# A change to a kernel

A Trainium2 kernel in raw Bass. Each change is traced through the code before it is run; then its result is given, and at the end why.

## The inputs

From the reference program:

~~~python
kernel_name = 'mk_recurrent_d4_jaxref_r8_4d6f2a'
~~~

The reference program's inputs, by name, type and shape:

~~~text
L0_attn_x: float32 [16, 256, 128]
L0_attn_Wq: float32 [128, 512]
L0_attn_Wk: float32 [128, 512]
L0_attn_Wv: float32 [128, 512]
L0_attn_betas: float32 [1, 8, 1, 64]
L0_attn_Wo: float32 [512, 128]
L0_ffn_W_fc: float32 [512, 128]
L0_ffn_ln_w: float32 [512]
L0_ffn_ln_b: float32 [512]
L0_ffn_W_proj: float32 [128, 512]
L1_attn_W_qkv: float32 [128, 384]
L1_attn_b_qkv: float32 [384]
L1_attn_W_proj: float32 [128, 128]
L1_attn_b_proj: float32 [128]
L1_ffn_router_kernel_DE: float32 [128, 8]
L1_ffn_kernel_gating_EDF: float32 [8, 128, 256]
L1_ffn_kernel_up_EDF: float32 [8, 128, 256]
L1_ffn_kernel_down_EFD: float32 [8, 256, 128]
L2_attn_Wq: float32 [128, 128]
L2_attn_bq: float32 [128]
L2_attn_Wk: float32 [128, 128]
L2_attn_bk: float32 [128]
L2_attn_Wv: float32 [128, 128]
L2_attn_bv: float32 [128]
L2_attn_Wo: float32 [128, 128]
L2_attn_bo: float32 [128]
L2_attn_beta: float32 [1]
L2_ffn_wg: float32 [128, 8]
L2_ffn_w1: float32 [8, 128, 512]
L2_ffn_b1: float32 [8, 512]
L2_ffn_w2: float32 [8, 512, 128]
L2_ffn_b2: float32 [8, 128]
L3_attn_in_proj_w: float32 [512, 128]
L3_attn_conv_w: float32 [256, 4]
L3_attn_conv_b: float32 [256]
L3_attn_x_proj_w: float32 [96, 256]
L3_attn_dt_proj_w: float32 [256, 64]
L3_attn_dt_proj_b: float32 [256]
L3_attn_A_log: float32 [256, 16]
L3_attn_D: float32 [256]
L3_attn_out_proj_w: float32 [128, 256]
L3_ffn_Wq: float32 [128, 128]
L3_ffn_bq: float32 [128]
L3_ffn_Wk: float32 [128, 128]
L3_ffn_bk: float32 [128]
L3_ffn_Wv: float32 [128, 128]
L3_ffn_bv: float32 [128]
L3_ffn_Wo: float32 [128, 128]
L3_ffn_bo: float32 [128]
L3_ffn_Wg: float32 [128, 8]
L3_ffn_bg: float32 [8]
L3_ffn_W1: float32 [8, 128, 512]
L3_ffn_b1: float32 [8, 512]
L3_ffn_W2: float32 [8, 512, 128]
L3_ffn_b2: float32 [8, 128]
L3_ffn_g1: float32 [128]
L3_ffn_be1: float32 [128]
L3_ffn_g2: float32 [128]
L3_ffn_be2: float32 [128]
~~~

## The kernel

This version passes the check below. Parts that the changes do not touch are left out, as marked.

~~~python
from contextlib import ExitStack
import concourse.bass as bass
from concourse import mybir
ALU = mybir.AluOpType
ACT = mybir.ActivationFunctionType
AX = mybir.AxisListType.X
F32 = mybir.dt.float32
P = 128
NSEQ, T, D = 16, 256, 128
TILES = T // P
LN_EPS = 1e-5
LAYERS = 4
# ... lines 13 to 19 left out
ROWS = 32
GR = ROWS // HD1
def later(n):
    return not isinstance(n, int) or n > 0
def bcast(ap, n):
    return ap.unsqueeze(2).to_broadcast([ap.shape[0], ap.shape[1], n])
class Core:
    pass
def layer_norm_buffers(nc, ctx, c):
    c.stats = ctx.enter_context(nc.sbuf_tensor("ln_stats", [P, TILES, 6], F32))
    c.meanvar = ctx.enter_context(nc.sbuf_tensor("ln_meanvar", [P, TILES, 2], F32))
    c.var_eps = ctx.enter_context(nc.sbuf_tensor("ln_var_eps", [P, TILES], F32))
    c.rstd = ctx.enter_context(nc.sbuf_tensor("ln_rstd", [P, TILES], F32))
    c.minus_half = ctx.enter_context(nc.sbuf_tensor("minus_half", [P, 8], F32))
    c.xn = ctx.enter_context(nc.sbuf_tensor("xn", [P, TILES, D], F32))
    c.xnT = ctx.enter_context(nc.sbuf_tensor("xnT", [P, T], F32))
# ... lines 36 to 38 left out
    before = nc.snapshot_sems()
# ... lines 40 to 44 left out
        self.var_ready = sem(name + "_var_ready")
# ... lines 46 to 64 left out
        done = nc.vector.tensor_scalar(c.xn[:, a, :], c.x[:, 2 * m + a, :], c.meanvar[:, a, 0:1],
                                       c.rstd[:, a:a + 1], ALU.subtract, ALU.mult)
# ... lines 67 to 70 left out
        done = nc.tensor.transpose(bank[:, a * P:(a + 1) * P], c.xn[:, a, :], c.ident[:, :])
# ... lines 72 to 76 left out
E2, F2 = 8, 512
CAP2 = NSEQ * T // E2
# ... lines 79 to 82 left out
SG = 4
class RouteBuffers:
    def __init__(self, sb, sem):
        self.logits = sb("r_logits", [P, TILES, 8])
        self.most = sb("r_most", [P, TILES])
        self.total = sb("r_total", [P, TILES])
        self.recip = sb("r_recip", [P, TILES])
        self.probs = sb("r_probs", [P, TILES, 8])
        self.best = sb("r_best", [P, TILES, 8])
        self.index = sb("r_index", [P, TILES, 8], mybir.dt.uint32)
        self.place = sb("r_place", [P, TILES, 8])
        self.shifted = sem("r_shifted")
        self.exped = sem("r_exped")
def route_shift(nc, r, bank_cols, bank_read, bias=None):
    v = nc.vector
    if bias is None:
        v.tensor_copy(r.logits[:, :, :], bank_cols).then_inc(bank_read, 1)
    else:
        v.tensor_tensor(r.logits[:, :, :], bank_cols, bias, ALU.add).then_inc(bank_read, 1)
    v.drain()
    v.tensor_reduce(r.most[:, :], r.logits[:, :, :], AX, ALU.max)
    v.drain()
    v.tensor_tensor(r.logits[:, :, :], r.logits[:, :, :], bcast(r.most[:, :], 8), ALU.subtract)\
        .then_inc(r.shifted, 1)
def route_exp(nc, r, n):
    nc.scalar.wait_ge(r.shifted, n + 1)
    nc.scalar.activation(r.logits[:, :, :], r.logits[:, :, :], ACT.Exp).then_inc(r.exped, 1)
def route_best(nc, r, n):
    v = nc.vector
    v.wait_ge(r.exped, n + 1)
    v.tensor_reduce(r.total[:, :], r.logits[:, :, :], AX, ALU.add)
    v.drain()
    v.reciprocal(r.recip[:, :], r.total[:, :])
    v.drain()
    v.tensor_tensor(r.probs[:, :, :], r.logits[:, :, :], bcast(r.recip[:, :], 8), ALU.mult)
    v.drain()
    for a in range(TILES):
        v.max(r.best[:, a, :], r.probs[:, a, :])
    v.drain()
    for a in range(TILES):
        v.max_index(r.index[:, a, :], r.best[:, a, :], r.probs[:, a, :])
    v.drain()
    v.tensor_copy(r.place[:, :, :], r.index[:, :, :])
# ... lines 126 to 133 left out
def setup(nc, ctx, ctx01, A, c):
    def sb_all(name, shape):
        return ctx.enter_context(nc.sbuf_tensor(name, shape, F32))
    def sb(name, shape):
        return ctx01.enter_context(nc.sbuf_tensor(name, shape, F32))
    layer_norm_buffers(nc, ctx, c)
    c.x = sb_all("x", [P, TILES * (NSEQ + 1), D])
    c.ident = sb_all("ident", [P, P])
    c.iota8 = sb_all("iota8", [P, 8])
# ... lines 143 to 149 left out
    c.same_head = sb_all("same_head", [P, 3, P])
    c.until = sb_all("until", [P, P])
# ... lines 152 to 154 left out
    c.w2_loaded = ctx.enter_context(nc.semaphore("w2_loaded"))
# ... lines 156 to 158 left out
    c.gate = sb("gate", [P, H0 * DK0])
# ... lines 160 to 178 left out
    c.x2_zeroed = ctx.enter_context(nc.semaphore("x2_zeroed"))
# ... lines 180 to 185 left out
    with ExitStack() as tmp:
        wfc = tmp.enter_context(nc.sbuf_tensor("wfc", [P, F0 // P, D], F32))
        wproj = tmp.enter_context(nc.sbuf_tensor("wproj", [P, F0], F32))
        ones = tmp.enter_context(nc.sbuf_tensor("ones", [P, P], F32))
# ... lines 190 to 195 left out
        def _(sp):
# ... lines 197 to 199 left out
            sp.dma_start(c.x[:, 0:TILES * NSEQ, :], x_rows).then_inc(c.x_loaded, 16)
# ... lines 201 to 216 left out
            for name in ("Wq", "Wk", "Wv", "Wo"):
                sp.dma_start(c.w2[name][:, :], A["L2_attn_" + name]).then_inc(c.w2_loaded, 16)
            for name in ("bq", "bk", "bv", "bo"):
                sp.dma_start(c.w2[name][:, :], A["L2_attn_" + name].partition_broadcast(P)).then_inc(c.w2_loaded, 16)
            for dst, src in (
                    (c.beta[:, :], A["L2_attn_beta"].partition_broadcast(P)),
                    (c.same_head[:, :, :], A["const_same_head"]), (c.until[:, :], A["const_until"]),
                    (c.wg2[:, :], A["L2_ffn_wg"]),
                    (c.w12[:, :, :], A["L2_ffn_w1"].rearrange("e d f -> d e f")),
                    (c.b12[:, :, :], A["L2_ffn_b1"].rearrange("e (k p) -> p e k", p=P)),
                    (c.w22[:, :, :, :], A["L2_ffn_w2"].rearrange("e (k p) d -> p e k d", p=P))):
                with nc.allow_non_contiguous_dma("the columns of b1 are small"):
                    sp.dma_start(dst, src).then_inc(c.w2_loaded, 16)
            sp.wait_ge(zeros_made, 1)
            sp.dma_start(c.x2_sorted.rearrange("(t p) d -> p t d", p=P),
                         c.x[:, TILES * NSEQ:TILES * NSEQ + 1, :].to_broadcast([P, TILES * NSEQ + TILES, D])).then_inc(c.x2_zeroed, 16)
            sp.dma_start(c.y2_sorted[TRASH2:, :].rearrange("(a p) d -> p a d", p=P), c.x[:, TILES * NSEQ:, :]).then_inc(c.w2_loaded, 16)
        @block.scalar
        def _(act):
            betas = A["L0_attn_betas"].rearrange("a h b v -> (a b) (h v)")
            act.dma_start(c.gate[:, :], betas[0].partition_broadcast(P)).then_inc(gate_ready, 16)
            with nc.allow_non_contiguous_dma("two small columns"):
# ... lines 239 to 241 left out
            nc.scalar.activation(c.gate[:, :], c.gate[:, :], ACT.Sigmoid).then_inc(gate_ready, 1)
        @block.gpsimd
        def _(pool):
            nc.gpsimd.memset(c.minus_half[:, :], -0.5)
            nc.gpsimd.memset(c.x[:, TILES * NSEQ:, :], 0.0)
# ... lines 247 to 286 left out
        def _(pe):
            pe.wait_ge(consts_made, 1)
            pe.wait_ge(abs_sums, 1)
            nc.tensor.matmul(bank[2][:, 0:2], ones[:, :], sums[:, :], start=True, stop=True).then_inc(totals, 1)
# ... lines 291 to 295 left out
def layer0(nc, c):
    with ExitStack() as ctx:
        def sb(name, shape):
            return ctx.enter_context(nc.sbuf_tensor("a0_" + name, shape, F32))
        def sem(name):
            return layer_semaphore(nc, "l0_" + name)
        bank = [ctx.enter_context(nc.psum_tensor(f"l0_bank{i}", [P, 512], F32)) for i in range(8)]
        qk = sb("qk", [P, NCH0, 2, T])
# ... lines 304 to 307 left out
        AG = TILES * H0 // 2
        top = sb("top", [P, 2, AG])
        shifted = sb("shifted", [P, 2, AG, SEG])
        recip = sb("recip", [P, TILES, H0])
        total = sb("total", [P, AG, 2])
        probsT = sb("probsT", [P, 2, AG, P])
        memT = sb("memT", [P, 2, 3 * P])
        rden = sb("rden", [P, TILES, HALF0])
        part = sb("part", [P, TILES, HALF0, DK0])
        part2 = sb("part2", [P, TILES, HALF0, DK0])
        att = sb("att", [P, TILES, H0 * DK0])
# ... lines 319 to 353 left out
        def _(pe):
            pe.sem_inc(free[1], 1)
            for i in (2, 3, 4, 5, 6, 7):
                pe.sem_inc(free[i], 1)
            norm_transpose(nc, c, s, 0, bank[0])
            with pe.Fori(0, NSEQ) as n:
# ... lines 360 to 381 left out
                for odd in range(2):
                    rows = slice(DK0 * odd, DK0 * odd + DK0)
# ... lines 384 to 392 left out
                def memory_scores(hd):
                    b = 4 + hd % 2
                    pe.wait_ge(free[b], PER45 * n + hd // 2 + 1)
                    rows = slice(DK0 * (hd % 2), DK0 * (hd % 2) + DK0)
# ... lines 397 to 464 left out
        def _(act):
            norm_copy(nc, c, s, 0, bank[0], free[0])
            with act.Fori(0, NSEQ) as n:
# ... lines 468 to 481 left out
                for a in range(TILES):
                    act.wait_ge(shifted_ready, TILES * n + a + 2)
                    rows = shifted[:, a, :, :].rearrange("p h k -> p (h k)")
# ... lines 485 to 635 left out
def layer1(nc, c):
    with ExitStack() as ctx:
        def sb(name, shape, dtype=F32):
            return ctx.enter_context(nc.sbuf_tensor("b1_" + name, shape, dtype))
        def sem(name):
            return layer_semaphore(nc, "l1_" + name)
# ... lines 642 to 645 left out
        RP = 4
# ... lines 647 to 656 left out
        total = sb("total", [P, TILES, H1])
        recip = sb("recip", [P, TILES, H1])
# ... lines 659 to 685 left out
        logits_in_psum = sem("logits_in_psum")
# ... lines 687 to 717 left out
            def route(m):
                pe.wait_ge(read[2], PERB * m + 1)
                for a in range(TILES):
                    done = nc.tensor.matmul(bank[2][:, a * E1:(a + 1) * E1], c.xnT[:, a * P:(a + 1) * P],
                                            c.router1[:, :], start=True, stop=True)
                done.then_inc(logits_in_psum, 1)
# ... lines 724 to 808 left out
        def _(act):
            act.wait_ge(zeroed, 1)
            norm_copy(nc, c, s, 0, bank[5], read[5])
            with act.Fori(0, NSEQ) as n:
# ... lines 813 to 816 left out
                def exp_scores(h):
                    act.wait_ge(read[1 + h % 2], PERB * n + h // 2 + 3)
                    for a, cols in enumerate((slice(0, P), slice(P, 3 * P))):
                        done = nc.scalar.activation(neg[:, h % RP, cols], neg[:, h % RP, cols], ACT.Exp,
                                                    bias=nmax[:, h % RP, a:a + 1], scale=-1.0,
# ... lines 822 to 833 left out
                def copy_kT(g):
                    rows = slice(ROWS * g, ROWS * (g + 1))
                    return nc.scalar.activation(kT[rows, g, :], bank[0][rows, T:2 * T], ACT.Copy).then_inc(turned, 1)
# ... lines 837 to 842 left out
                for k in range(H1 + 2):
# ... lines 844 to 847 left out
                    if k == 0:
                        act.wait_ge(diff_ready, n + 1)
                        nc.scalar.activation(ediff[:, :], diff[:, :], ACT.Exp).then_inc(ediff_ready, 1)
# ... lines 851 to 855 left out
                nc.scalar.activation(th_z[:, :, :], acc[:, :, :], ACT.Tanh, scale=0.5).then_inc(th_z_ready, 1)
                act.wait_ge(yT_in_psum, n + 1)
                nc.scalar.activation(yT[:, :], bank[0][:, 0:T], ACT.Copy).then_inc(read[0], 1)
# ... lines 859 to 864 left out
        def _(dve):
# ... lines 866 to 869 left out
            def take_qkv(m):
# ... lines 871 to 875 left out
                dve.wait_ge(logits_in_psum, m + 1)
# ... lines 877 to 896 left out
            with dve.Fori(0, NSEQ) as n:
# ... lines 898 to 918 left out
                def accumulate(e):
                    dve.wait_ge(down_in_psum, E1 * n + e + 1)
                    for a in range(TILES):
                        rows = bank[7][:, a * D:(a + 1) * D]
# ... lines 923 to 973 left out
                nc.vector.tensor_tensor(y[:, :, :].rearrange("p a (h v) -> p (a h) v", v=HD1),
                                        bank[0][:, 0:TILES * D].rearrange("p (g v) -> p g v", v=HD1),
                                        bcast(recip[:, :, :].rearrange("p a h -> p (a h)"), HD1), ALU.mult)\
# ... lines 977 to 981 left out
                nc.vector.tensor_tensor(s_out[:, :, :], bank[0][:, 0:TILES * D].rearrange("p (a d) -> p a d", d=D),
                                        c.bproj1[:, :].unsqueeze(1).to_broadcast([P, TILES, D]), ALU.add)\
                    .then_inc(read[0], 1)
                rotate(1)
                dve.wait_ge(th_z_ready, n + 1)
                close_layer(nc, c, n, s_out[:, :, :], acc[:, :, :], th_z[:, :, :], u[:, :, :])
TRASH2 = NSEQ * T
TPB = 256
def l2_memory(nc, ctx, c):
    NTK = TILES * NSEQ
    c.s_all2 = ctx.enter_context(nc.sbuf_tensor("l2_s_all", [P, NTK, D], F32))
    c.b22 = ctx.enter_context(nc.sbuf_tensor("l2_b22", [P, E2, D], F32))
    c.b22_loaded = ctx.enter_context(nc.semaphore("b22_loaded"))
    c.gate_all2 = ctx.enter_context(nc.sbuf_tensor("l2_gate_all", [P, NTK], F32))
    c.slot_all2 = ctx.enter_context(nc.sbuf_tensor("l2_slot_all", [P, NTK], mybir.dt.uint32))
def l2_attention(nc, c):
    with ExitStack() as ctx:
        def sb(name, shape, dtype=F32):
# ... lines 1000 to 1015 stand in the diff
        cum = sb("cum", [P, 3, T])
# ... lines 1017 to 1028 stand in the diff
        xn_ready = sem("xn_ready")
        xnT_in_psum = sem("xnT_in_psum")
        xnT_ready = sem("xnT_ready")
        weights_turned = sem("weights_turned")
        weights_copied = sem("weights_copied")
        biases_turned = sem("biases_turned")
        attention_ready = sem("attention_weights_ready")
# ... lines 1036 to 1041 stand in the diff
        qk_in_psum = sem("qk_in_psum")
        qk_exped = sem("qk_exped")
        qk_ready = sem("qk_ready")
# ... lines 1045 to 1050 stand in the diff
        s_taken = sem("s_taken")
        slots_ready = sem("slots_ready")
        scattered = sem("scattered")
        xn_free = sem("xn_free")
        trash_loaded = sem("trash_loaded")
        act_step = sem("act_step")
        pool_step = sem("pool_step")
        block = ctx.enter_context(nc.Block())
        @block.sync
        def _(sp):
            sp.dma_start(trash[:, :], c.A["const_trash"]).then_inc(trash_loaded, 16)
# ... lines 1062 to 1066 left out
        def _(pe):
            pe.wait_ge(c.w2_loaded, c.W2_ALL)
            for i, name in enumerate(("Wq", "Wk", "Wv", "Wo")):
                done = nc.tensor.transpose(qk_bank[:, i * P:(i + 1) * P], c.w2[name][:, :], c.ident[:, :])
            done.then_inc(weights_turned, 1)
            pe.wait_ge(weights_copied, 1)
# ... lines 1073 to 1127 stand in the diff
                        done = nc.tensor.matmul(s_bank[:, a * D:(a + 1) * D], attT[:, a * P:(a + 1) * P],
                                                wT[:, 3, :], start=True, stop=True)
                    done.then_inc(s_in_psum, 1)
        @block.scalar
# ... lines 1132 to 1172 stand in the diff
            def power(m):
                pool.wait_ge(var_ready, m + 1)
# ... lines 1175 to 1200 stand in the diff
            for dst, src in ((proj, [wT[:, i, :] for i in range(3)]),
                             (brow, [c.w2[name][:, :] for name in ("bq", "bk", "bv")])):
                for i in range(2):
                    pair = src[i].rearrange("p (h o) -> p h o", o=2)
                    out = dst[:, i, :].rearrange("p (h o) -> p h o", o=2)
                    v.tensor_tensor(out[:, :, 0], pair[:, :, 0], pair[:, :, 1], ALU.subtract)
                    v.tensor_tensor(out[:, :, 1], pair[:, :, 1], pair[:, :, 0], ALU.subtract)
                pair = src[2].rearrange("p (h o) -> p h o", o=2)
                for i in range(2):
                    v.tensor_copy(dst[:, 2 + i, :].rearrange("p (h o) -> p h o", o=2), bcast(pair[:, :, i], 2))
# ... lines 1211 to 1215 left out
            for i in range(4):
                col = v_bank[:, i * P:i * P + 1]
                if i < 2:
                    v.tensor_scalar(bcol[:, i:i + 1], col, nbeta[:, 0:1], None, ALU.mult)
# ... lines 1220 to 1302 stand in the diff
            return ctx.enter_context(nc.sbuf_tensor("c2e_" + name, shape, dtype))
        def sem(name):
            return layer_semaphore(nc, "l2e_" + name)
        NT = NSEQ * T // TPB
        KF = F2 // P
        XB = 4
        turn_bank = [ctx.enter_context(nc.psum_tensor(f"c2e_turn{i}", [P, 512], F32)) for i in range(2)]
# ... lines 1310 to 1325 left out
        def _(sp):
            def rows(dram, t):
                return dram[TPB * t:TPB * (t + 1), :].rearrange("(a p) d -> p a d", p=P)
            for t in range(NT):
                if t >= XB:
                    sp.wait_ge(xgT_in_psum, t - XB + 1)
                sp.dma_start(xg[:, t % XB, :, :], rows(c.x2_sorted, t)).then_inc(xg_loaded[t % XB], 16)
                if t >= XB:
                    u = t - XB
                    sp.wait_ge(yo_ready, u + 1)
                    sp.dma_start(rows(c.y2_sorted, u), yo[:, u % 2, :, :]).then_inc(yo_stored[u % 2], 16)
            for u in range(NT - XB, NT):
                sp.wait_ge(yo_ready, u + 1)
                sp.dma_start(rows(c.y2_sorted, u), yo[:, u % 2, :, :]).then_inc(yo_stored[u % 2], 16)
# ... lines 1340 to 1342 left out
        def _(pe):
            def turn(t):
                pe.wait_ge(xg_loaded[t % XB], 16 * (t // XB + 1))
                if t >= 2:
                    pe.wait_ge(xgT_ready, t - 1)
                for a in range(TILES):
                    done = nc.tensor.transpose(turn_bank[t % 2][:, a * P:(a + 1) * P], xg[:, t % XB, a, :], c.ident[:, :])
                done.then_inc(xgT_in_psum, 1)
# ... lines 1351 to 1380 left out
        def _(act):
            for t in range(NT):
# ... lines 1383 to 1385 left out
                for k in range(KF):
                    if k % 2 == 0:
                        act.wait_ge(hid_in_psum, 2 * t + k // 2 + 1)
                    done = nc.scalar.activation(hid[:, t % 2, k, :], hid_bank[t % 2][:, k, :], ACT.Gelu_apprx_tanh,
                                                bias=c.b12[:, e, k:k + 1])
                done.then_inc(hid_ready, 1)
        @block.vector
        def _(dve):
            def copy_xgT(t):
# ... lines 1395 to 1397 left out
                nc.vector.tensor_copy(xgT[:, t % 2, :], turn_bank[t % 2][:, 0:T]).then_inc(xgT_ready, 1)
# ... lines 1399 to 1411 left out
def l2_combine(nc, c):
    with ExitStack() as ctx:
# ... lines 1414 to 1416 left out
        def sb(name, shape, dtype=F32):
            return ctx.enter_context(nc.sbuf_tensor("c2c_" + name, shape, dtype))
        def sem(name):
            return layer_semaphore(nc, "l2c_" + name)
# ... lines 1421 to 1437 left out
        def _(act):
            for g in range(NGR):
# ... lines 1440 to 1442 left out
                for i in range(G):
                    t = G * g + i
                    done = nc.scalar.activation(z[:, g % 2, i, :], yg[:, g % YB, i, :], ACT.Silu,
                                                scale=c.gate_all2[:, t:t + 1])
# ... lines 1447 to 1459 left out
def layer3_weights(nc, ctx, A, c):
    def sb(name, shape):
        return ctx.enter_context(nc.sbuf_tensor("w3_" + name, shape, F32))
# ... lines 1463 to 1492 left out
def layer3(nc, c):
    w = c.w3
    with ExitStack() as ctx:
        def sb(name, shape, dtype=F32):
            return ctx.enter_context(nc.sbuf_tensor("d3_" + name, shape, dtype))
        def sem(name):
            return layer_semaphore(nc, "l3_" + name)
# ... lines 1500 to 1508 left out
        PAD = DCONV - 1
# ... lines 1510 to 1515 left out
        xn = sb("xn2", [P, 2, TILES, D])
        xpad = sb("xpad", [P, PAD + T])
        xnT = xpad[:, PAD:]
# ... lines 1519 to 1542 left out
        qk = sb("qk", [P, TILES, 2, H3, ROWS])
# ... lines 1544 to 1547 left out
        recip = sb("recip", [P, TILES, H3])
# ... lines 1549 to 1553 left out
        rows = acc = c.same_head[:, 0:TILES, :]
        s_out, th_z, u = yT[:, :].rearrange("p (a d) -> p a d", d=D), x1, y
        stats = sb("stats", [P, TILES, 6])
        meanvar = sb("meanvar", [P, TILES, 2])
        var_eps = sb("var_eps", [P, TILES])
# ... lines 1559 to 1573 left out
        xnT_ready = sem("xnT_ready")
# ... lines 1575 to 1595 left out
        var_ready = sem("var_ready")
# ... lines 1597 to 1600 left out
        logits_in_psum = sem("logits_in_psum")
        logits_taken = sem("logits_taken")
# ... lines 1603 to 1629 left out
        pool_step = sem("pool_step")
# ... lines 1631 to 1846 left out
            def copy_xnT(m):
                act.wait_ge(s.xnT_in_psum, m + 1)
                v.activation(xnT, bank[:, 5, 0:T], ACT.Copy).then_inc(xnT_ready, 1)
# ... lines 1850 to 2019 left out
        def _(dve):
# ... lines 2021 to 2148 left out
            with dve.Fori(0, NSEQ // 4) as m:
                for q in range(4):
# ... lines 2151 to 2202 left out
                    dve.wait_ge(logits_in_psum, n + 1)
# ... lines 2204 to 2249 left out
                    inner_apply(rows[:, :, :], w.g2, w.be2, 2 * n + 2).then_inc(gate_ready, 1)
# ... lines 2251 to 2270 left out
def store(nc, c, out):
    with ExitStack() as ctx:
# ... lines 2273 to 2275 left out
        def _(sp):
            rows = out.rearrange("b (a p) d -> p (b a) d", p=P)
            sp.dma_start(rows, c.x[:, 0:TILES * NSEQ, :]).then_inc(stored, 16)
            sp.wait_ge(stored, 16)
def program(nc, A, out):
    with ExitStack() as ctx:
        c = Core()
        c.A = A
        c.x2_sorted, c.y2_sorted = (nc.dram_tensor(k, (TRASH2 + TILES * P, D), F32, kind="Internal").ap()
                                    for k in ("x2_sorted", "y2_sorted"))
        with ExitStack() as ctx01:
            setup(nc, ctx, ctx01, A, c)
            run_layer(nc, c, layer0)
            if LAYERS >= 2:
                run_layer(nc, c, layer1)
# ... lines 2291 to 2300 left out
def shape_constants():
# ... lines 2302 to 2305 left out
    k = {"const_iota8": np.tile(np.arange(8, dtype=f), (P, 1)),
         "const_causal": np.concatenate([tri, np.zeros((P, P), f), tri], 1),
         "const_row_mask": ((i[:, None] // HD1) % GR == np.arange(GR)[None, :]).astype(f)}
    pairs = np.arange(1, HD1 // 2 + 1, dtype=f)
    theta = f(1) / f(10000) ** (f(2) * (pairs - f(1)) / f(HD1))
    angle = (np.arange(T, dtype=f)[:, None] * theta[None, :]).astype(f)
    same = np.zeros((P, 3, P), f)
    for d in range(2):
        same[:, d, :] = (i[:, None] // 2 == i[None, :] // 2) & (i[None, :] % 2 == d)
    same[:, 2, :] = i[:, None] // 2 == i[None, :] // 2
    k["const_same_head"] = same
    k["const_until"] = (i[:, None] <= i[None, :]).astype(f)
    k["const_cos1"] = np.tile(np.cos(angle).astype(f), (1, 2 * H1))
    k["const_sin1"] = np.tile(np.sin(angle).astype(f), (1, 2 * H1))
    k["const_trash"] = (TRASH2 + i[:, None] + P * np.arange(TILES)[None, :]).astype(f)
    return k
def kernel(**inputs):
    import numpy as _np
    import concourse.bacc as _bacc
    from concourse.bass_utils import run_bass_kernel_spmd as _run
    nc = _bacc.Bacc("TRN2", target_bir_lowering=False, num_devices=1)
    arrays, aps = {}, {}
    for name, value in {**inputs, **shape_constants()}.items():
        a = _np.ascontiguousarray(value)
        arrays[f"in_{name}_dram"] = a
        aps[name] = nc.dram_tensor(f"in_{name}_dram", a.shape, F32, kind="ExternalInput").ap()
    out = nc.dram_tensor("out_dram", (NSEQ, T, D), F32, kind="ExternalOutput").ap()
# ... lines 2333 to 2335 left out
~~~

## The check

Each version is built for the chip and then run in the instruction-level simulator with its race detector on. The run must end, and the outputs must be finite and agree with the reference within bounds. A version can fail by a data race, a semaphore race, a deadlock, NaN or inf, wrong values, a read of memory that it has not written, or a refusal by the build. The simulator fills memory that was never written with NaN and refuses most reads of bytes that still belong to an earlier tile.

## Change 1, to the kernel above

~~~diff
--- before.py
+++ after.py
@@ -1000,16 +1000,20 @@
             return ctx.enter_context(nc.sbuf_tensor("c2_" + name, shape, dtype))
         def sem(name):
             return layer_semaphore(nc, "l2_" + name)
-        turn_bank, lg_bank, cnt_bank, qk_bank, v_bank, att_bank, s_bank = (
+        RB = 4
+        RT = RB * TILES
+        ROUND = 2 * RB
+        assert NSEQ == 2 * ROUND
+        turn_bank, lg_bank, cnt_bank, qk_bank, v_bank, att_bank, den_bank, s_bank = (
             ctx.enter_context(nc.psum_tensor(f"l2_{k}_bank", [P, 512], F32))
-            for k in ("turn", "lg", "cnt", "qk", "v", "att", "s"))
+            for k in ("turn", "lg", "cnt", "qk", "v", "att", "den", "s"))
         ones = sb("ones", [P, T])
         wT = sb("wT", [P, 4, P])
         proj = sb("proj", [P, 4, P])
         brow = sb("brow", [P, 4, P])
         bcol = sb("bcol", [P, 4])
         nbeta = sb("nbeta", [P, 1])
-        xn = sb("xn", [P, 2, TILES, D])
+        xn = sb("xn", [P, ROUND, TILES, D])
         xnT = sb("xnT", [P, 2, T])
         qk = sb("qk", [P, 2, 2, T])
         kvk = sb("kvk", [P, 2, T])
@@ -1017,12 +1021,15 @@
         qcum = sb("qcum", [P, 3, T])
         rden = sb("rden", [P, T])
         attT = sb("attT", [P, T])
-        r = RouteBuffers(sb, sem)
-        mask = sb("mask", [P, TILES, E2])
-        rank_e = sb("rank_e", [P, TILES, E2])
-        rank, fits, where = (sb(k, [P, TILES]) for k in ("rank", "fits", "where"))
-        slot = sb("slot", [P, 2, TILES], mybir.dt.uint32)
+        logits = sb("logits", [P, RT, E2])
+        most, total, top, recip, place, gate = (sb(k, [P, RT]) for k in ("most", "total", "top", "recip", "place", "gate"))
+        order = sb("order", [P, RT, E2])
+        mask = sb("mask", [P, RT + 1, E2])
+        rank_e = sb("rank_e", [P, RT, E2])
+        rank, fits, where = (sb(k, [P, RT]) for k in ("rank", "fits", "where"))
+        slot = sb("slot", [P, 2, RT], mybir.dt.uint32)
         seen = sb("seen", [P, E2])
+        from_end = sb("from_end", [P, E2])
         trash = sb("trash", [P, TILES])
         var_ready = sem("var_ready")
         rstd_ready = sem("rstd_ready")
@@ -1036,6 +1043,7 @@
         beta_exp = sem("beta_exp")
         logits_in_psum = sem("logits_in_psum")
         logits_taken = sem("logits_taken")
+        logits_exped = sem("logits_exped")
         mask_ready = sem("mask_ready")
         count_in_psum = sem("count_in_psum")
         count_taken = sem("count_taken")
@@ -1045,6 +1053,7 @@
         v_in_psum = sem("v_in_psum")
         v_taken = sem("v_taken")
         qcum_ready = sem("qcum_ready")
+        den_in_psum = sem("den_in_psum")
         att_in_psum = sem("att_in_psum")
         attT_ready = sem("attT_ready")
         s_in_psum = sem("s_in_psum")
@@ -1073,55 +1082,63 @@
             for i in range(4):
                 done = nc.tensor.transpose(v_bank[:, i * P:(i + 1) * P], brow[:, i, :], c.ident[:, :])
             done.then_inc(biases_turned, 1)
-            def turn(m, par):
+            def turn(m, q):
                 pe.wait_ge(xn_ready, m + 1)
                 if later(m):
                     pe.wait_ge(xnT_ready, m)
                 for a in range(TILES):
-                    done = nc.tensor.transpose(turn_bank[:, a * P:(a + 1) * P], xn[:, par, a, :], c.ident[:, :])
+                    done = nc.tensor.transpose(turn_bank[:, a * P:(a + 1) * P], xn[:, q, a, :], c.ident[:, :])
                 done.then_inc(xnT_in_psum, 1)
-            def logits(m, par):
+            def route(m, q, batch):
                 pe.wait_ge(xnT_ready, m + 1)
-                if later(m):
-                    pe.wait_ge(logits_taken, m)
-                for a in range(TILES):
-                    done = nc.tensor.matmul(lg_bank[:, a * E2:(a + 1) * E2], xnT[:, par, a * P:(a + 1) * P],
+                if q % RB == 0 and later(m):
+                    pe.wait_ge(logits_taken, batch)
+                for a in range(TILES):
+                    t = TILES * (q % RB) + a
+                    done = nc.tensor.matmul(lg_bank[:, t * E2:(t + 1) * E2], xnT[:, q % 2, a * P:(a + 1) * P],
                                             c.wg2[:, :], start=True, stop=True)
                 done.then_inc(logits_in_psum, 1)
-            def project(m, par):
+            def project(m, q):
                 if later(m):
                     pe.wait_ge(qk_exped, m)
                 for i in range(2):
-                    done = nc.tensor.matmul(qk_bank[:, i * T:(i + 1) * T], proj[:, i, :], xnT[:, par, :],
+                    done = nc.tensor.matmul(qk_bank[:, i * T:(i + 1) * T], proj[:, i, :], xnT[:, q % 2, :],
                                             start=True, stop=True)
                 done.then_inc(qk_in_psum, 1)
                 if later(m):
                     pe.wait_ge(v_taken, m)
                 for i in range(2):
-                    done = nc.tensor.matmul(v_bank[:, i * T:(i + 1) * T], proj[:, 2 + i, :], xnT[:, par, :],
+                    done = nc.tensor.matmul(v_bank[:, i * T:(i + 1) * T], proj[:, 2 + i, :], xnT[:, q % 2, :],
                                             start=True, stop=True)
                 done.then_inc(v_in_psum, 1)
             turn(0, 0)
             pe.wait_ge(attention_ready, 1)
-            logits(0, 0)
+            pe.wait_ge(xnT_ready, 1)
             project(0, 0)
-            with pe.Fori(0, NSEQ // 2) as m:
-                for par in range(2):
-                    n = 2 * m + par
-                    pe.wait_ge(mask_ready, n + 1)
-                    pe.wait_ge(count_taken, n + 1)
-                    both = mask[:, :, :].rearrange("p a e -> p (a e)")
-                    nc.tensor.matmul(cnt_bank[:, 0:2 * E2], c.until[:, :], both, start=True, stop=True)
-                    nc.tensor.matmul(cnt_bank[:, 2 * E2:4 * E2], ones[:, 0:P], both, start=True, stop=True)\
-                        .then_inc(count_in_psum, 1)
-                    turn(n + 1, 1 - par)
-                    logits(n + 1, 1 - par)
-                    pe.wait_ge(qcum_ready, n + 1)
+            route(0, 0, 0)
+            with pe.Fori(0, NSEQ // ROUND) as m:
+                for q in range(ROUND):
+                    n, batch = ROUND * m + q, 2 * m + q // RB
+                    turn(n + 1, (q + 1) % ROUND)
+                    pe.wait_ge(xnT_ready, n + 2)
+                    project(n + 1, (q + 1) % ROUND)
+                    route(n + 1, (q + 1) % ROUND, 2 * m + (q + 1) // RB)
+                    pe.wait_ge(qcum_ready, n + 2)
+                    nc.tensor.matmul(den_bank[:, 0:T], c.same_head[:, 2, :], qcum[:, 2, :],
+                                     start=True, stop=True).then_inc(den_in_psum, 1)
                     nc.tensor.matmul(att_bank[:, 0:T], c.same_head[:, 0, :], qcum[:, 0, :], start=True, stop=False)
-                    nc.tensor.matmul(att_bank[:, 0:T], c.same_head[:, 1, :], qcum[:, 1, :], start=False, stop=True)
-                    nc.tensor.matmul(att_bank[:, T:2 * T], c.same_head[:, 2, :], qcum[:, 2, :],
-                                     start=True, stop=True).then_inc(att_in_psum, 1)
-                    project(n + 1, 1 - par)
+                    nc.tensor.matmul(att_bank[:, 0:T], c.same_head[:, 1, :], qcum[:, 1, :], start=False, stop=True)\
+                        .then_inc(att_in_psum, 1)
+                    if q % RB == RB - 1:
+                        pe.wait_ge(mask_ready, batch + 1)
+                        pe.wait_ge(count_taken, batch + 1)
+                        nc.tensor.matmul(cnt_bank[:, 0:(RT + 1) * E2], c.until[:, :],
+                                         mask[:, :, :].rearrange("p t e -> p (t e)"), start=True, stop=False)
+                        for t in range(RT):
+                            done = nc.tensor.matmul(cnt_bank[:, (t + 1) * E2:(RT + 1) * E2], ones[:, 0:P],
+                                                    mask[:, t, :].unsqueeze(1).to_broadcast([P, RT - t, E2]),
+                                                    start=False, stop=(t == RT - 1))
+                        done.then_inc(count_in_psum, 1)
                     pe.wait_ge(attT_ready, n + 1)
                     pe.wait_ge(s_taken, n + 1)
                     for a in range(TILES):
@@ -1132,41 +1149,39 @@
         def _(act):
             act.wait_ge(c.w2_loaded, c.W2_ALL)
             nc.scalar.activation(c.beta[:, :], c.beta[:, :], ACT.Exp).then_inc(beta_exp, 1)
-            def copy_xnT(m, par):
+            def copy_xnT(m, q):
                 act.wait_ge(xnT_in_psum, m + 1)
-                nc.scalar.activation(xnT[:, par, :], turn_bank[:, 0:T], ACT.Copy).then_inc(xnT_ready, 1)
-            def exp_qk(m, par):
+                nc.scalar.activation(xnT[:, q % 2, :], turn_bank[:, 0:T], ACT.Copy).then_inc(xnT_ready, 1)
+            def exp_qk(m, q):
                 act.wait_ge(qk_in_psum, m + 1)
                 if later(m):
                     act.wait_ge(qcum_ready, m)
                 for i in range(2):
-                    done = nc.scalar.activation(qk[:, par, i, :], qk_bank[:, i * T:(i + 1) * T], ACT.Exp,
+                    done = nc.scalar.activation(qk[:, q % 2, i, :], qk_bank[:, i * T:(i + 1) * T], ACT.Exp,
                                                 bias=bcol[:, i:i + 1], scale=nbeta[:, 0:1])
                 done.then_inc(qk_exped, 1)
                 act.drain()
-                nc.scalar.activation(qk[:, par, :, :], qk[:, par, :, :], ACT.Ln, bias=1.0)
+                nc.scalar.activation(qk[:, q % 2, :, :], qk[:, q % 2, :, :], ACT.Ln, bias=1.0)
                 act.drain()
-                nc.scalar.activation(qk[:, par, :, :], qk[:, par, :, :], ACT.Exp, scale=-1.0).then_inc(qk_ready, 1)
+                nc.scalar.activation(qk[:, q % 2, :, :], qk[:, q % 2, :, :], ACT.Exp, scale=-1.0).then_inc(qk_ready, 1)
             def take_s(m):
                 act.wait_ge(s_in_psum, m + 1)
                 act.sem_inc(act_step, 1)
                 nc.scalar.activation(c.s_all2[:, bass.ds(TILES * m, TILES), :],
                                      s_bank[:, 0:TILES * D].rearrange("p (a d) -> p a d", d=D), ACT.Copy)\
                     .then_inc(s_taken, 1)
-            def exp_route(m):
-                act.wait_ge(r.shifted, m + 1)
-                nc.scalar.activation(r.logits[:, :, :], r.logits[:, :, :], ACT.Exp).then_inc(r.exped, 1)
             copy_xnT(0, 0)
-            exp_route(0)
             act.wait_ge(attention_ready, 1)
             act.sem_inc(s_taken, 1)
             exp_qk(0, 0)
-            with act.Fori(0, NSEQ // 2) as m:
-                for par in range(2):
-                    n = 2 * m + par
-                    copy_xnT(n + 1, 1 - par)
-                    exp_route(n + 1)
-                    exp_qk(n + 1, 1 - par)
+            with act.Fori(0, NSEQ // ROUND) as m:
+                for q in range(ROUND):
+                    n, batch = ROUND * m + q, 2 * m + q // RB
+                    if q % RB == RB - 1:
+                        act.wait_ge(logits_taken, batch + 1)
+                        nc.scalar.activation(logits[:, :, :], logits[:, :, :], ACT.Exp).then_inc(logits_exped, 1)
+                    copy_xnT(n + 1, q + 1)
+                    exp_qk(n + 1, q + 1)
                     take_s(n)
         @block.gpsimd
         def _(pool):
@@ -1175,26 +1190,32 @@
                 nc.gpsimd.tensor_tensor(c.rstd[:, :], c.var_eps[:, :], c.minus_half[:, 0:TILES], ALU.pow)\
                     .then_inc(rstd_ready, 1)
             power(0)
+            power(1)
             pool.wait_ge(c.x2_zeroed, 16)
-            with pool.Fori(0, NSEQ // 2) as m:
-                for par in range(2):
-                    n = 2 * m + par
-                    power(n + 1)
-                    pool.wait_ge(slots_ready, n + 1)
-                    pool.sem_inc(pool_step, 1)
-                    for a in range(TILES):
-                        nc.gpsimd.indirect_dma_start(c.x2_sorted, bass.IndirectOffsetOnAxis(ap=slot[:, par, a:a + 1], axis=0),
-                                                     xn[:, par, a, :], None).then_inc(scattered, 16)
-                    pool.wait_ge(scattered, 16 * TILES * n + 16 * TILES)
-                    pool.sem_inc(xn_free, 1)
+            with pool.Fori(0, NSEQ // ROUND) as m:
+                for q in range(ROUND):
+                    n, batch = ROUND * m + q, 2 * m + q // RB
+                    power(n + 2)
+                    if q % RB == RB - 1:
+                        pool.wait_ge(slots_ready, batch + 1)
+                        pool.sem_inc(pool_step, 1)
+                        for t in range(RT):
+                            nc.gpsimd.indirect_dma_start(
+                                c.x2_sorted, bass.IndirectOffsetOnAxis(ap=slot[:, q // RB, t:t + 1], axis=0),
+                                xn[:, RB * (q // RB) + t // TILES, t % TILES, :], None).then_inc(scattered, 16)
+                        pool.wait_ge(scattered, 16 * RT * (batch + 1))
+                        pool.sem_inc(xn_free, 1)
         @block.vector
         def _(dve):
             v = nc.vector
             dve.wait_ge(trash_loaded, 16)
             v.memset(seen[:, :], 0.0)
             v.memset(ones[:, :], 1.0)
+            v.memset(mask[:, RT, :], 0.0)
+            v.tensor_scalar(from_end[:, :], c.iota8[:, :], -float(E2), None, ALU.add)
             dve.sem_inc(count_taken, 1)
             dve.sem_inc(xn_free, 1)
+            dve.sem_inc(qcum_ready, 1)
             dve.wait_ge(weights_turned, 1)
             v.tensor_copy(wT[:, :, :], qk_bank[:, :].rearrange("p (i d) -> p i d", i=4))
             v.drain()
@@ -1220,83 +1241,115 @@
                 else:
                     v.tensor_copy(bcol[:, i:i + 1], col)
             v.drain().then_inc(attention_ready, 2)
+            def stats_one(m):
+                for a in range(TILES):
+                    v.bn_stats(c.stats[:, a, :], c.x[:, TILES * m + a, :])
+            def stats_two():
+                for a in range(TILES):
+                    v.bn_aggr(c.meanvar[:, a, :], c.stats[:, a, :])
+            def stats_three():
+                v.tensor_scalar(c.var_eps[:, :], c.meanvar[:, :, 1], LN_EPS, None, ALU.add).then_inc(var_ready, 1)
             def stats(m):
-                for a in range(TILES):
-                    v.bn_stats(c.stats[:, a, :], c.x[:, 2 * m + a, :])
-                v.drain()
-                for a in range(TILES):
-                    v.bn_aggr(c.meanvar[:, a, :], c.stats[:, a, :])
-                v.drain()
-                v.tensor_scalar(c.var_eps[:, :], c.meanvar[:, :, 1], LN_EPS, None, ALU.add).then_inc(var_ready, 1)
-            def apply(m, par):
+                stats_one(m)
+                v.drain()
+                stats_two()
+                v.drain()
+                stats_three()
+            def apply(m, q):
                 dve.wait_ge(rstd_ready, m + 1)
-                if later(m):
-                    dve.wait_ge(xn_free, m)
-                for a in range(TILES):
-                    done = v.tensor_scalar(xn[:, par, a, :], c.x[:, 2 * m + a, :], c.meanvar[:, a, 0:1],
+                for a in range(TILES):
+                    done = v.tensor_scalar(xn[:, q, a, :], c.x[:, TILES * m + a, :], c.meanvar[:, a, 0:1],
                                            c.rstd[:, a:a + 1], ALU.subtract, ALU.mult)
                 done.then_inc(xn_ready, 1)
-            def shift(m):
-                dve.wait_ge(logits_in_psum, m + 1)
-                route_shift(nc, r, lg_bank[:, 0:TILES * E2].rearrange("p (a e) -> p a e", e=E2), logits_taken)
+            wide_trash = trash[:, :].unsqueeze(1).to_broadcast([P, RB, TILES])
+            def by_sequence(x):
+                return x[:, :].rearrange("p (b a) -> p b a", a=TILES)
+            def shift_logits(n):
+                rows = lg_bank[:, 0:RT * E2].rearrange("p (t e) -> p t e", e=E2)
+                dve.wait_ge(logits_in_psum, n + 1)
+                v.tensor_reduce(most[:, :], rows, AX, ALU.max)
+                v.drain()
+                v.tensor_tensor(logits[:, :, :], rows, bcast(most[:, :], E2), ALU.subtract).then_inc(logits_taken, 1)
+            def find_best(batch):
+                dve.wait_ge(logits_exped, batch + 1)
+                v.tensor_reduce(total[:, :], logits[:, :, :], AX, ALU.add)
+                v.tensor_reduce(top[:, :], logits[:, :, :], AX, ALU.max)
+                v.drain()
+                v.tensor_tensor(order[:, :, :], logits[:, :, :], bcast(top[:, :], E2), ALU.is_equal)
+                v.reciprocal(recip[:, :], total[:, :])
+                v.drain()
+                v.scalar_tensor_tensor(out=order[:, :, :], in0=order[:, :, :], scalar=-float(E2),
+                                       in1=c.iota8[:, :].unsqueeze(1).to_broadcast([P, RT, E2]),
+                                       op0=ALU.mult, op1=ALU.add)
+                v.tensor_tensor(gate[:, :], top[:, :], recip[:, :], ALU.mult)
+                v.drain()
+                v.tensor_reduce(place[:, :], order[:, :, :], AX, ALU.min)
+                v.drain()
+                v.tensor_tensor(mask[:, 0:RT, :], from_end[:, :].unsqueeze(1).to_broadcast([P, RT, E2]),
+                                bcast(place[:, :], E2), ALU.is_equal).then_inc(mask_ready, 1)
+            def find_slots(batch, half):
+                dve.wait_ge(count_in_psum, batch + 1)
+                v.tensor_tensor(rank_e[:, :, :], cnt_bank[:, 0:RT * E2].rearrange("p (t e) -> p t e", e=E2),
+                                seen[:, :].unsqueeze(1).to_broadcast([P, RT, E2]), ALU.add)
+                v.drain()
+                v.tensor_tensor(rank_e[:, :, :], rank_e[:, :, :], mask[:, 0:RT, :], ALU.mult)
+                v.tensor_tensor(seen[:, :], seen[:, :], cnt_bank[:, RT * E2:(RT + 1) * E2], ALU.add)\
+                    .then_inc(count_taken, 1)
+                v.drain()
+                v.tensor_reduce(rank[:, :], rank_e[:, :, :], AX, ALU.add)
+                v.drain()
+                v.tensor_scalar(fits[:, :], rank[:, :], float(CAP2), None, ALU.is_le)
+                v.scalar_tensor_tensor(out=where[:, :], in0=place[:, :], scalar=float(CAP2), in1=rank[:, :],
+                                       op0=ALU.mult, op1=ALU.add)
+                v.drain()
+                v.scalar_tensor_tensor(out=by_sequence(where), in0=by_sequence(where), scalar=float(E2 * CAP2 - 1),
+                                       in1=wide_trash, op0=ALU.add, op1=ALU.subtract)
+                v.tensor_tensor(c.gate_all2[:, bass.ds(RT * batch, RT)], gate[:, :], fits[:, :], ALU.mult)
+                v.drain()
+                v.tensor_tensor(where[:, :], where[:, :], fits[:, :], ALU.mult)
+                v.drain()
+                v.tensor_tensor(by_sequence(where), by_sequence(where), wide_trash, ALU.add)
+                v.drain()
+                v.tensor_copy(slot[:, half, :], where[:, :]).then_inc(slots_ready, 1)
+                v.tensor_copy(c.slot_all2[:, bass.ds(RT * batch, RT)], where[:, :])
             stats(0)
             apply(0, 0)
-            shift(0)
-            with dve.Fori(0, NSEQ // 2) as m:
-                for par in range(2):
-                    n = 2 * m + par
-                    stats(n + 1)
-                    route_best(nc, r, n)
-                    v.drain()
-                    for a in range(TILES):
-                        done = v.tensor_scalar(mask[:, a, :], c.iota8[:, :], r.place[:, a, 0:1], None, ALU.is_equal)
-                    done.then_inc(mask_ready, 1)
+            v.drain()
+            stats(1)
+            with dve.Fori(0, NSEQ // ROUND) as m:
+                for q in range(ROUND):
+                    n, batch, half = ROUND * m + q, 2 * m + q // RB, q // RB
+                    closing = q % RB == RB - 1
+                    if closing:
+                        shift_logits(n)
+                        dve.wait_ge(xn_free, batch + 1)
+                    apply(n + 1, (q + 1) % ROUND)
                     dve.wait_ge(qk_ready, n + 1)
                     dve.wait_ge(v_in_psum, n + 1)
                     for i in range(2):
                         done = v.scalar_tensor_tensor(out=kvk[:, i, :], in0=v_bank[:, i * T:(i + 1) * T],
-                                                      scalar=bcol[:, 2 + i:3 + i], in1=qk[:, par, 1, :],
+                                                      scalar=bcol[:, 2 + i:3 + i], in1=qk[:, q % 2, 1, :],
                                                       op0=ALU.add, op1=ALU.mult)
                     done.then_inc(v_taken, 1)
+                    stats_one(n + 2 if q < ROUND - 1 else ROUND + 1)
                     v.drain()
                     for i in range(3):
-                        v.tensor_tensor_scan(cum[:, i, :], ones[:, :], kvk[:, i, :] if i < 2 else qk[:, par, 1, :], 0.0,
+                        v.tensor_tensor_scan(cum[:, i, :], ones[:, :], kvk[:, i, :] if i < 2 else qk[:, q % 2, 1, :], 0.0,
                                              ALU.mult, ALU.add)
-                    apply(n + 1, 1 - par)
+                    stats_two()
                     v.drain()
-                    v.tensor_tensor(qcum[:, :, :], cum[:, :, :], qk[:, par, 0, :].unsqueeze(1).to_broadcast([P, 3, T]),
+                    v.tensor_tensor(qcum[:, :, :], cum[:, :, :], qk[:, q % 2, 0, :].unsqueeze(1).to_broadcast([P, 3, T]),
                                     ALU.mult).then_inc(qcum_ready, 1)
-                    dve.wait_ge(count_in_psum, n + 1)
-                    count = cnt_bank[:, 0:TILES * E2].rearrange("p (a e) -> p a e", e=E2)
-                    v.tensor_tensor(rank_e[:, :, :], count, seen[:, :].unsqueeze(1).to_broadcast([P, TILES, E2]), ALU.add)
+                    stats_three()
+                    if closing:
+                        find_best(batch)
+                    dve.wait_ge(den_in_psum, n + 1)
+                    v.reciprocal(rden[:, :], den_bank[:, 0:T])
                     v.drain()
-                    v.tensor_tensor(rank_e[:, 1, :], rank_e[:, 1, :], cnt_bank[:, 2 * E2:3 * E2], ALU.add)
-                    v.tensor_tensor(seen[:, :], seen[:, :], cnt_bank[:, 2 * E2:3 * E2], ALU.add)
-                    v.drain()
-                    v.tensor_tensor(rank_e[:, :, :], rank_e[:, :, :], mask[:, :, :], ALU.mult)
-                    v.tensor_tensor(seen[:, :], seen[:, :], cnt_bank[:, 3 * E2:4 * E2], ALU.add).then_inc(count_taken, 1)
-                    v.drain()
-                    v.tensor_reduce(rank[:, :], rank_e[:, :, :], AX, ALU.add)
-                    v.drain()
-                    v.tensor_scalar(fits[:, :], rank[:, :], float(CAP2), None, ALU.is_le)
-                    v.scalar_tensor_tensor(out=where[:, :], in0=r.place[:, :, 0], scalar=float(CAP2), in1=rank[:, :],
-                                           op0=ALU.mult, op1=ALU.add)
-                    v.drain()
-                    v.scalar_tensor_tensor(out=where[:, :], in0=where[:, :], scalar=-1.0, in1=trash[:, :],
-                                           op0=ALU.add, op1=ALU.subtract)
-                    v.tensor_tensor(c.gate_all2[:, bass.ds(TILES * n, TILES)], r.best[:, :, 0], fits[:, :], ALU.mult)
-                    v.drain()
-                    v.tensor_tensor(where[:, :], where[:, :], fits[:, :], ALU.mult)
-                    v.drain()
-                    v.tensor_tensor(where[:, :], where[:, :], trash[:, :], ALU.add)
-                    v.drain()
-                    v.tensor_copy(slot[:, par, :], where[:, :]).then_inc(slots_ready, 1)
-                    v.tensor_copy(c.slot_all2[:, bass.ds(TILES * n, TILES)], where[:, :])
-                    shift(n + 1)
                     dve.wait_ge(att_in_psum, n + 1)
-                    v.reciprocal(rden[:, :], att_bank[:, T:2 * T])
-                    v.drain()
                     v.tensor_tensor(attT[:, :], att_bank[:, 0:T], rden[:, :], ALU.mult).then_inc(attT_ready, 1)
+                    if closing:
+                        find_slots(batch, half)
 def l2_experts(nc, c):
     with ExitStack() as ctx:
         def sb(name, shape, dtype=F32):
~~~

### Trace

1. The hunks, in order.
- Buffers: an eighth PSUM bank `den`; `xn` goes from 2 to 8 sequences; routing buffers become `[P, 8]` or `[P, 8, 8]`; `mask` has 9 rows; `from_end` is new; `RouteBuffers` is gone from this layer.
- Semaphores: `logits_exped` and `den_in_psum` are added; `r_shifted` and `r_exped` leave with their waits.
- PE: `route` packs four sequences into `lg_bank`; `project` moves ahead; the denominator goes to `den_bank`; counts are made once per four sequences.
- ACT: the route Exp runs once per batch.
- Pool: `power` runs two ahead; eight scatters per batch.
- DVE: statistics are split; the batch functions `shift_logits`, `find_best` and `find_slots` are new.

2. Banks and widths. Eight `[P, 512]` F32 tensors fill the 8 banks of 2 KiB. `lg_bank` uses 64 columns, `cnt_bank` 72, `den_bank` 256. `xn` grows by 6 KiB per partition and the other buffers by about 2 KiB. The full SBUF total cannot be formed from the printed lines.

3. Do the indices stay inside? At m=1, q=7, n=15: `apply(n + 1, ...)` reads tiles 32 and 33 of the 34 in `c.x`, the zeroed pad. `stats_one(n + 2 if q < ROUND - 1 else ROUND + 1)` gives 9 at q=7; for m=0 that equals n+2, and for m=1 it is a harmless stand-in for 17. At q=6, m=1 it gives 16, the pad. In bounds.

4. Statistics. The prologue runs stats 0, apply 0, a drain, stats 1. In trip n, `apply(n+1)` waits `rstd_ready` n+2, so `power(n+1)` has read `var_eps` before `stats_three` overwrites it. `stats_two` writes `meanvar` after the drain that follows apply. `power(n+2)` waits `var_ready` n+3, so `rstd` is not replaced under apply. The last `power(17)` needs 18 increments: 2 from the prologue and 16 from the loop. Exact.

5. First trips for deadlock. n=0: DVE apply(1) gives `xn_ready` 2, then waits `qk_ready` 1 and `v_in_psum` 1, both from the prologue. `qcum_ready` goes from its seed 1 to 2. PE turn(1), ACT copy, project(1) with `qk_exped` 1 and `v_taken` 1, route(1), then `pe.wait_ge(qcum_ready, n + 2)`, which is 2. ACT `exp_qk(1)` waits `qcum_ready` 1, the seed. DVE receives den and att, then signals attT. It runs.

6. n=3, the first close. DVE waits `logits_in_psum` 4: route(0) in the prologue and route(1) to route(3) in trips 0 to 2. It increments `logits_taken` to 1. ACT begins with that wait and then sets `logits_exped` 1. `xn_free` 1 is the seed. PE route(4) waits `logits_taken` 1. DVE `find_best` sets `mask_ready` before it waits for den, and PE waits for the mask only after den and att. PE then makes the counts, and DVE finishes attT before `find_slots`. There is no cycle.

7. n=7 and n=15. At n=7, apply(8) needs `rstd_ready` 9, and `power(8)` is Pool's q=6 step, after the scatters of batch 0; those need only `slots_ready` 1 from n=3. `xn_free` 2 comes from the same scatters. At n=15, `xn_free` 4 is the seed plus batches 0, 1 and 2. `scattered` ends at 16·8·4 = 512.

8. Reuse of buffers. apply(4) at n=3 fills xn slot 4. At n=11 slot 4 is refilled after `xn_free` 3, so batch 1 has left slots 4 to 7. `slot` half 0 is rewritten at n=11 after that same wait. `xnT` half n+1 is rewritten only after turn(n+1), queued behind route(n); the Trainium skill's TensorE page says matmuls start and complete in program order. `qk` half n+1 waits `qcum_ready` n+1, meaning qcum n-1 is done.

9. PSUM sharing. `lg_bank`: PE's next write after a close waits `logits_taken`, which the second reader increments after a drain. `den_bank` may be read while PE writes att, but they are different banks. The next den write follows the s matmuls, which waited `attT_ready`. `cnt_bank` waits `count_taken`, incremented by the last reader after a drain. No collision is found.

10. Count arithmetic. The first matmul starts all 72 columns with a prefix count in each tile; row 8 of `mask` is the memset zero. For t=0 the moving operand is 8·8 = 64 columns into 8:72; for t=7 it is 8 into 64:72. So tile u gets its prefix plus all earlier tiles, and columns 64:72 get the batch total. Does a later start clear bits within the group? By the PSUM page of the Trainium skill a matmul clears them with `first_mm`, and just one matmul of the group has it. The step-0 moving operand is a plain 3-D read with an equal element count; the text does not settle whether the builder wants equal ranks.

11. Routing arithmetic. `order` is index minus 8 at the maximum, so `place` = index - 8, and it is matched against `from_end` = iota - 8; ties take the lowest index. `where` = (index-8)·512 + rank + 4095 - trash = index·512 + rank - 1 - trash; times fits, plus trash. All values are small integers, exact in fp32. Gate = top/total, the best probability. Each producer and consumer on DVE has a drain between, and each tensor_tensor has at most one PSUM input.

12. Scatter destinations. `wide_trash` gives all four sequences of a batch the same trash rows, and eight scatters are issued before `pool.wait_ge(scattered, 16 * RT * (batch + 1))`. Could two write one row? Tokens over capacity at the same partition and `a` in two sequences of a batch do. The Trainium skill's DMA page says two DMAs on one queue are not ordered, so these writes truly race. Before, the two scatters in flight used trash rows 128 apart, with a wait before the next sequence.

13. What does that race alter? The experts read `rows(c.x2_sorted, t)` up to row 4096, so the trash rows of `x2_sorted` are not read in the printed lines, and `y2_sorted` has its own zeroed trash. Values stand either way. Whether the detector reports it depends on whether it follows indirect rows and whether the inputs overflow in this pattern; neither is shown. The former code already had two unordered scatters into the same tensor, so destinations are not compared as whole tensors without regard to queue.

14. Weighing. Waits, reuse and arithmetic close. The riskiest access is the set of overlapping trash rows in step 12, a possible data race on bytes nobody reads. Next is the rank of the broadcast moving operand. The values are protected by `E2 * CAP2 - 1` and the fits multiply. The forecast is a pass, with a data race as the main alternative.

Verdict before the run: it passes the check (chance of passing: 69 in 100).

### Result

The version failed with a data race.

~~~text
RaceCondition: Single-core race (core 0)
WRITE(x2_sorted) without proper synchronization with prior op WRITE(x2_sorted) that updates l2_scattered to 432, but this WRITE only waited on l2_scattered >= 384 since its last clear or decrement (161 increments before that are not counted). Both are SDMA packets (numbered per (queue, engine) ring, over the whole run, in the order their producers registered them): prior is packet #26 on SWDGE queue 0 (qPoolDynamic) engine 11; current is packet #28 on SWDGE queue 0 (qPoolDynamic) engine 11: same ring (engine 11), but no packet from #26 up to (not including) #28 carries DMB or WB, and a bit on  [cut]
Prior Instruction I-2534 :  PL DMACopy out=[dt.float32@x2_sorted_set:[[128, 4352], [1, 128]]] in=[dt.float32@c2_xn_set+1280:[[2048, 128], [1, 128]], dt.uint32@c2_slot_set+10:[[16, 128], [1, 1]], R[Pool_last_index_2532]] queue=qPoolDynamic mode=Copy oob_is_err=True cce_op=AluOpType.bypass single_packet=False ant_dge_precooked=False  update:S[l2_scattered]+=16
Current Instruction I-2540 :  PL DMACopy out=[dt.float32@x2_sorted_set:[[128, 4352], [1, 128]]] in=[dt.float32@c2_xn_set+1536:[[2048, 128], [1, 128]], dt.uint32@c2_slot_set+12:[[16, 128], [1, 1]], R[Pool_last_index_2538]] queue=qPoolDynamic mode=Copy oob_is_err=True cce_op=AluOpType.bypass single_packet=False ant_dge_precooked=False  update:S[l2_scattered]+=16
~~~

## Trying a fix

Step 12 found it. Prior slot+10 is half 1, t=2; current slot+12 is t=4: sequences 5 and 6, a=0, sharing `wide_trash` rows. The latter waited only 384, not 432. The repair waits per sequence; separate trash rows would enlarge constants, tensors and zeroing.

~~~diff
--- before.py
+++ after.py
@@ -1204,5 +1204,6 @@
                                 c.x2_sorted, bass.IndirectOffsetOnAxis(ap=slot[:, q // RB, t:t + 1], axis=0),
                                 xn[:, RB * (q // RB) + t // TILES, t % TILES, :], None).then_inc(scattered, 16)
-                        pool.wait_ge(scattered, 16 * RT * (batch + 1))
+                            if t % TILES == TILES - 1:
+                                pool.wait_ge(scattered, 16 * RT * batch + 16 * (t + 1))
                         pool.sem_inc(xn_free, 1)
         @block.vector
~~~

In batch 3 the scatter at t=4 now follows a wait for 384 + 64 = 448, which covers 432. Only the two scatters of one sequence stay in flight, and their trash rows are 128 apart. At t=7 the wait equals the old one, so `xn_free` keeps its meaning. The waits rest only on scatters already issued, so no cycle arises. A fault in a later stage, hidden by this stop, is the main risk. Chance of passing: 88 in 100.

The patched version passed the check.

The run confirms that a completion wait per sequence removes the reported race; the patched version was not run on a chip. It cures the fault: no two scatters with the same trash rows are in flight together. It gives up the overlap of all eight scatters in a batch, kept rows included. The batched routing, counts and slots stay. In the try, "sequences 5 and 6" are slots of `xn`: a count of 432 belongs to batch 3, so the two scatters carry sequences 13 and 14. A separate set of trash rows for each t, in `const_trash` and both DRAM tensors, is the other place to mend.

## Why change 1 failed

The rule is the one that step 12 cites: a write that follows another write to the same bytes is not ordered by the ring they share. Here a wait for the full completion count of the first scatter has to order them.

The first kernel had two scatters in flight, with trash rows 128 apart, and waited before the next sequence. Kept tokens get distinct rows, so only the trash rows can coincide.

A chip would run the same race, but the printed expert loads of `x2_sorted` stop at row 4096, so no printed line reads those bytes.

The trace in hindsight. Step 12 found the fault; steps 13 and 14 talked it away. Step 13 doubted that the detector "follows indirect rows", and step 14 named the overlapping trash rows the riskiest access, but on "bytes nobody reads", and still forecast a pass. The check fails on a data race whether or not the bytes are read later. Step 13's own argument pointed the other way: the passing kernel already had two unordered scatters into `x2_sorted`, kept apart only by their rows, which suggests that rows are compared. Whether tokens overflow depends on inputs not printed, but `fits` and the trash rows exist for that case.

Step 2's "about 2 KiB" for the other buffers is too high: the new routing buffers hold 1440 bytes per partition against 512 before, so 928 bytes more, before padding. The doubt about the rank of the broadcast matmul operand is settled by the patched version, which keeps that operand unchanged and built and passed.

To carry over. When a change puts more indirect scatters in flight before one completion wait, check that every destination row, dump rows included, is distinct across all of them, or put a completion wait between the scatters that share a row. Unread bytes do not excuse an unordered write under this check.
